# A change to a kernel

A Trainium2 kernel in raw Bass. Each change is traced through the code before it is run; then its result is given, and at the end why.

## The inputs

From the reference program:

~~~python
kernel_name = 'mk_vit_tower_d1_tok_img256_r4_03af98'
~~~

The reference program's inputs, by name, type and shape:

~~~text
x: float32 [4, 1, 1024, 64]
L0_tok_d_gamma_batched: float32 [1024, 1024]
L0_tok_Wq: float32 [64, 64]
L0_tok_bq: float32 [64]
L0_tok_Wk: float32 [64, 64]
L0_tok_bk: float32 [64]
L0_tok_Wv: float32 [64, 64]
L0_tok_bv: float32 [64]
L0_tok_Wo: float32 [64, 64]
L0_tok_bo: float32 [64]
L0_tok_prelu_a: float32 []
L0_attn_qkv_w: float32 [64, 192]
L0_attn_qkv_b: float32 [192]
L0_attn_proj_w: float32 [64, 64]
L0_attn_proj_b: float32 [64]
L0_attn_rpb_table: float32 [127, 8]
L0_ffn_gamma: float32 [64]
L0_ffn_beta: float32 [64]
L0_ffn_Wr: float32 [64, 8]
L0_ffn_br: float32 [8]
L0_ffn_W1: float32 [8, 64, 128]
L0_ffn_b1: float32 [8, 128]
L0_ffn_W2: float32 [8, 128, 64]
L0_ffn_b2: float32 [8, 64]
~~~

## The kernel

This version passes the check below. Parts that the changes do not touch are left out, as marked.

~~~python
import numpy as np
import concourse.bass as bass
from concourse import mybir
from contextlib import ExitStack
def vit_tower_kernel(nc, x_t, gamma_t, tok_pack, aug_pack, wide_pack, b2_rows, rpb_rev, out):
    fp32 = mybir.dt.float32
    bf16 = mybir.dt.bfloat16
    ALU = mybir.AluOpType
    ACT = mybir.ActivationFunctionType
    AX = mybir.AxisListType.X
    P = 128
    D, N_ALL = x_t.shape
    T = gamma_t.shape[0]
    B = N_ALL // T
    NT = T // P
    HALF = T // 2
    NH, RPB = rpb_rev.shape
    DH = D // NH
    G = B * NH
    PARTS = 3
    E = b2_rows.shape[0] // PARTS
    HID = wide_pack.shape[0]
    MAXROW = 96
    RING = 4
    VC = 32
    FW = 2 * P
    CH = 512
    NCH = N_ALL // CH
    KX = 96
    EPS = 1e-5
    SCALE = float(DH) ** -0.5
    LOWEST = -3.0e38
    ds = bass.ds
    qk_scratch = nc.dram_tensor("qk_parts", [PARTS, 2, G * DH, T], bf16).ap()
    v_scratch = nc.dram_tensor("v_padded", [G, P, NT * VC], fp32).ap()
    f_scratch = nc.dram_tensor("bias_parts", [G, PARTS, FW], bf16).ap()
    out_v = out.rearrange("(n p) d -> p n d", p=P)
    ctx = ExitStack()
    with ctx:
        def sb(name, shape, dt):
            return ctx.enter_context(nc.sbuf_tensor(name, shape, dt))
        def sem(name):
            return ctx.enter_context(nc.semaphore(name))
# ... lines 44 to 46 left out
        A = D + 1
# ... lines 48 to 100 left out
        vv_t = sb("vv_t", [P, HALF], fp32)
        hn_t = sb("hn_t", [D + 1, T], fp32)
        qk_h = sb("qk_h", [P, T], bf16)
        qk_rest = sb("qk_rest", [P, T], fp32)
        qk_m = sb("qk_m", [P, T], bf16)
        qk_l = sb("qk_l", [P, T], bf16)
        v_pad = sb("v_pad", [P, NH, NT, VC], fp32)
        q_ring = sb("q_ring", [P, RING, T], bf16)
        k_ring = sb("k_ring", [P, RING, T], bf16)
        x_ring = sb("x_ring", [P, RING, PARTS, P], bf16)
        v_ring = sb("v_ring", [P, RING, NT, VC], fp32)
        probs = sb("probs", [P, 4, T], fp32)
        nmax = sb("nmax", [P, 2, NT], fp32)
        max_rest = sb("max_rest", [P, 2, NT], fp32)
        max_p = sb("max_p", [P, 2, PARTS, NT], bf16)
        max_t = sb("max_t", [PARTS * NT, P], bf16)
        o_t = sb("o_t", [P, 2 * P], fp32)
        o_rec = sb("o_rec", [P, NT], fp32)
        attn = sb("attn", [P, NT, (G + 1) * DH], fp32)
        ao_t = sb("ao_t", [D + 1, 2, T], fp32)
        lg = sb("lg", [P, B * NT, E], fp32)
        lg2 = sb("lg2", [P, B * NT, E], fp32)
        eq = sb("eq", [P, B * NT, E], fp32)
        hot1 = sb("hot1", [P, B * NT, E], fp32)
        hot2 = sb("hot2", [P, B * NT, E], fp32)
        top1 = sb("top1", [P, B * NT], fp32)
        top2 = sb("top2", [P, B * NT], fp32)
        rk = sb("rk", [P, B * NT], fp32)
        gap = sb("gap", [P, B * NT], fp32)
        e_gap = sb("e_gap", [P, B * NT], fp32)
        den = sb("den", [P, B * NT], fp32)
        w_top1 = sb("w_top1", [P, B * NT], fp32)
        w_top2 = sb("w_top2", [P, B * NT], fp32)
        w_full = sb("w_full", [P, B * NT, E], fp32)
        w_rest = sb("w_rest", [P, B * NT, E], fp32)
        w_p = sb("w_p", [P, B * NT, PARTS, E], bf16)
        xn_all = gamma_sb[0:D + 1, 0:N_ALL // T, :].rearrange("p b t -> p (b t)")
# ... lines 138 to 142 left out
        ps = ctx.enter_context(nc.psum_tensor("ps", [P, 8, 512], fp32))
# ... lines 144 to 202 left out
        max_copied = sem("max_copied")
        s2_ready = sem("s2_ready")
        exp_done = [sem(f"exp_done{i}") for i in range(2)]
        pv_done = [sem(f"pv_done{i}") for i in range(4)]
        o_copied = [sem(f"o_copied{u}") for u in range(RING)]
        o_turned = sem("o_turned")
        o_normed = sem("o_normed")
        wt_cleared = sem("wt_cleared")
        ao_turned = sem("ao_turned")
# ... lines 212 to 231 left out
        rec_ready = sem("rec_ready")
# ... lines 233 to 236 left out
        N_OPERANDS = 2 * PARTS + 2
        S1A, S2A, PVB, MISC = 0, 4, 6, 7
        max_ps = ps[:, MISC, :].bitcast(bf16)[0:PARTS * NT, 4 * P:5 * P]
        FIRST_SCORES = {0: 1, 3: 2, 5: 1, 7: 1, 9: 1, 11: 1, 13: 2, 15: 7}
        FIRST_MAXIMA = {0: 1, 5: 1, 8: 2, 10: 4, 14: 1, 15: 7}
        block = ctx.enter_context(nc.Block())
        @block.sync
        def _(sp):
# ... lines 245 to 257 left out
            for b in range(2, B):
                sp.dma_start(x_all[0:D, T * b:T * (b + 1)], x_t[:, T * b:T * (b + 1)]).then_inc(x_loaded[b], 16)
            for counter in (*exp_done, *pv_done, *o_copied, *max_turned, *out_stored):
                sp.sem_inc(counter, 1)
            sp.wait_ge(f_ready, 1)
            for b in range(B):
                sp.dma_start(f_scratch[NH * b:NH * b + NH, :, :], f_p[:, :, :]).then_inc(f_stored, 16)
            def load_head(g, u):
                rows = PARTS * DH
                for i in range(PARTS):
                    q_i = qk_scratch[i, 0, ds(g * DH, DH), :].rearrange("(o d) t -> o d t", o=1)
                    sp.dma_start(q_ring[rows * i:rows * (i + 1), u, :],
                                 q_i.to_broadcast([PARTS, DH, T])).then_inc(operands[u], 16)
                    sp.dma_start(k_ring[rows * i:rows * (i + 1), u, :],
                                 qk_scratch[:, 1, ds(g * DH, DH), :]).then_inc(operands[u], 16)
                f_g = f_scratch[ds(g, 1), :, :]
                sp.dma_start(x_ring[:, u, :, :],
                             bass.AP(tensor=f_g.tensor, offset=f_g.offset, ap=[[1, P], [FW, PARTS], [1, P]])
                             ).then_inc(operands[u], 16)
                sp.dma_start(v_ring[:, u, :, :],
                             v_scratch[ds(g, 1), :, :].rearrange("o p n -> (o p) n")).then_inc(operands[u], 16)
            def send_max_rows(n, u):
                sp.wait_ge(max_copied, n + 1)
                sp.dma_start(q_ring[MAXROW:MAXROW + PARTS, u, :], max_t[:, :]).then_inc(max_rows[u], 16)
            for b in range(B):
                def store_parts(i, parts):
                    for qk in range(2):
                        sp.dma_start(qk_scratch[i, qk, D * b:D * b + D, :],
                                     parts[D * qk:D * qk + D, :]).then_inc(qk_stored[i], 16)
# ... lines 287 to 290 left out
                if b == B - 1:
                    send_max_rows(0, 0)
                sp.wait_ge(v_pad_ready, b + 1)
                sp.dma_start(v_scratch[NH * b:NH * b + NH, :, :].rearrange("h p n -> p h n"),
                             v_pad[:, :, :, :].rearrange("p h m c -> p h (m c)")).then_inc(v_stored, 16)
                sp.wait_ge(qk_l_ready, b + 1)
                store_parts(2, qk_l)
                if b == 0:
                    for i in range(PARTS):
                        sp.wait_ge(qk_stored[i], 2 * 16)
                    sp.wait_ge(v_stored, 16)
                    sp.wait_ge(f_stored, 16 * B)
                    sp.wait_ge(pads_ready, 1)
                    for u in range(RING):
                        load_head(u, u)
            for i in range(PARTS):
                sp.wait_ge(qk_stored[i], 2 * 16 * B)
            sp.wait_ge(v_stored, 16 * B)
            with sp.Fori(0, G // RING - 1) as it:
                for u in range(RING):
                    send_max_rows(it * RING + (u + 1), (u + 1) % RING)
                    sp.wait_ge(o_copied[u], it + 2)
                    load_head(it * RING + (u + RING), u)
            for u in range(RING - 1):
                send_max_rows(G - RING + u + 1, u + 1)
            with sp.Fori(0, NCH // 2) as c2:
                for i in range(2):
                    sp.wait_ge(out_ready, c2 * 2 + (i + 1))
                    sp.dma_start(out_v[:, ds(c2 * (2 * CH // P) + i * (CH // P), CH // P), :],
                                 out_s[:, i, :, :]).then_inc(out_stored[i], 16)
            for i in range(2):
                sp.wait_ge(out_stored[i], 16 * (NCH // 2) + 1)
        @block.gpsimd
        def _(pool):
            seq = [0]
            def after(ins):
                seq[0] += 1
                ins.then_inc(pool_seq, 1)
                pool.wait_ge(pool_seq, seq[0])
            gp = nc.gpsimd
            def ones_where(m, base, pattern, mult):
                return gp.affine_select(out=m, in_=m, compare_op=ALU.not_equal, fill=1.0, base=base,
                                        pattern=pattern, channel_multiplier=mult)
            after(gp.memset(ident[:, :], 0.0))
            ones_where(ident[:, :], 0, [[-1, P]], 1).then_inc(ident_ready, 1)
            for m, value in ((f_diff[:, :], 0.0), (b2_p[:, :, :], 0.0), (q_ring[D:P, :, :], 0.0),
                             (k_ring[D:P, :, :], 0.0), (k_ring[MAXROW:MAXROW + PARTS, :, :], 1.0)):
                after(gp.memset(m, value))
            after(gp.memset(v_pad[:, :, :, :], 0.0))
            after(gp.memset(v_pad[:, :, :, DH:DH + 1], 1.0))
            for m, value in ((o_t[:, :], 1.0), (hn_t[D:D + 1, :], 1.0), (ao_t[D:D + 1, :, :], 1.0)):
                after(gp.memset(m, value))
            gp.memset(flip_b[:, :], 0.0).then_inc(pads_ready, 1)
            pool.wait_ge(pads_ready, 1)
            for m in (ident_b[:, :], pair_sum[:, :], pick[:, :, :]):
                after(gp.memset(m, 0.0))
            after(ones_where(ident_b[:, :], 0, [[-1, P]], 1))
            after(ones_where(flip_b[:, :], 1 - P, [[1, P]], 1))
            for e in range(2):
                after(ones_where(pair_sum[:, :], -D * e, [[-1, D]], 1))
            for i in range(PARTS):
                after(ones_where(pick[:, :, :], -E * i, [[-1, E], [0, HID]], 1))
            gp.memset(ones_done[:, :], 0.0).then_inc(consts_ready, 1)
            pool.wait_ge(tables_ready, 1)
            def power(n):
                par = n % 2
                pool.wait_ge(var_ready, n + 1)
                gp.tensor_tensor(varm[:, par, :], var[:, par, :], inv_d[:, :], ALU.mult).then_inc(vare_ready, 1)
                pool.wait_ge(vare_ready, n * 2 + 1)
                gp.tensor_tensor(vare[:, par, :], varm[:, par, :], eps_s[:, :], ALU.add).then_inc(vare_ready, 1)
                pool.wait_ge(vare_ready, n * 2 + 2)
                return gp.tensor_tensor(rstd[:, par, :], vare[:, par, :], half_pow[:, :], ALU.pow)
            for b in range(B):
                power(b).then_inc(rstd_ready, 1)
            with pool.Fori(0, G // 2) as g2:
                for v in range(2):
                    g = g2 * 2 + v
# ... lines 368 to 371 left out
                    def step(n, ins):
                        ins.then_inc(max_seq, 1)
                        pool.wait_ge(max_seq, k + n)
# ... lines 375 to 387 left out
                def then(ins):
                    step[0] += 1
                    ins.then_inc(shrink_seq, 1)
                    pool.wait_ge(shrink_seq, step[0])
# ... lines 392 to 399 left out
        def _(act):
            A = nc.scalar
            def square(n):
                act.wait_ge(xc_ready, n + 1)
                act.wait_ge(var_ready, n)
                A.activation(sq[:, :, :], xc[:, n % 2, :, :], ACT.Square).then_inc(sq_ready, 1)
            def flat(a, b, rows=P):
                return ps[0:rows, a:b, :].rearrange("p a n -> p (a n)")
            def leave_g(b):
                act.wait_ge(g_projected, b + 1)
                if b >= 2:
                    act.wait_ge(tok_scored, (b - 1) * 2 * NT)
                A.activation(g_t[:, b % 2, :], flat(4, 6, KX), ACT.Copy).then_inc(g_copied, 1)
                act.wait_ge(vt_projected, b + 1)
                act.wait_ge(v_turned, b)
                A.activation(vt_s[:, :], ps[:, 6, :], ACT.Copy).then_inc(vt_copied, 1)
            def leave_v(b):
                act.wait_ge(v_turned, b + 1)
                if b >= 2:
                    act.wait_ge(tok_summed, (b - 1) * 2 * NT)
                A.activation(v_s[:, b % 2, :, :].rearrange("p (j c) d -> p c j d", j=2),
                             ps[:, 7, :].rearrange("p (c j d) -> p c j d", j=2, d=D),
                             ACT.Copy).then_inc(v_copied, 1)
            act.wait_ge(folded, 1)
            act.wait_ge(w_cleared, 1)
            A.activation(wqk[0:D + 1, 0:D + 1], ps[0:D + 1, 3, 0:D + 1], ACT.Copy).then_inc(folded_copied, 1)
            A.activation(wvo[0:D + 1, :], ps[0:D + 1, 3, P:P + D], ACT.Copy).then_inc(folded_copied, 1)
            leave_g(0)
            leave_v(0)
            def max_rows_copy(turned, par, sent, sent_slot):
                act.wait_ge(max_turned[par], turned + 1)
                if sent is not None:
                    act.wait_ge(max_rows[sent_slot], sent)
                A.activation(max_t[:, :], max_ps, ACT.Copy).then_inc(max_copied, 1)
            for b in range(B + 1):
                for u in range(2 * NT):
                    n = b - 1
                    if u == 0 and b > 0:
                        act.wait_ge(tok_summed, b * 2 * NT)
                        act.wait_ge(y_turned, n)
                        A.activation(ret_t[:, :], ps[:, 3, :], ACT.Copy).then_inc(ret_copied, 1)
                    if u == 4 and b + 1 < B:
                        leave_g(b + 1)
# ... lines 443 to 446 left out
                    if u == 10 and b > 0:
                        act.wait_ge(hn_turned, b)
                        act.wait_ge(pads_ready, 1)
                        act.wait_ge(vv_done, n)
                        A.activation(hn_t[0:D, :], flat(4, 6, D), ACT.Copy).then_inc(hn_t_copied, 1)
                    if u == 12 and b > 0:
                        act.wait_ge(qk_done, b)
                        act.wait_ge(tables_ready, 1)
                        act.wait_ge(qk_stored[0], n * 2 * 16)
                        A.activation(qk_h[:, :], flat(6, 8), ACT.Identity,
                                     scale=qk_scale[:, 0:1]).then_inc(qk_h_ready, 1)
                        act.wait_ge(vv_done, b)
                        A.activation(vv_t[:, :], ps[:, 4, :], ACT.Copy).then_inc(vv_copied, 1)
                    if u == 13 and b > 0:
                        act.wait_ge(qk_r_ready, b)
                        act.wait_ge(qk_stored[1], n * 2 * 16)
                        A.activation(qk_m[:, :], qk_rest[:, :], ACT.Copy).then_inc(qk_m_ready, 1)
                        if b == B:
                            max_rows_copy(1, 0, None, None)
                    if u == 14 and b > 0:
                        act.wait_ge(vv_turned, b)
                        act.wait_ge(v_stored, n * 16)
                        for j in range(2):
                            last = A.activation(
                                v_pad[:, :, NT // 2 * j:NT // 2 * (j + 1), 0:DH].rearrange("p h m c -> p m h c"),
                                ps[:, 5, :].rearrange("p (m j h c) -> p j m h c", j=2, h=NH, c=DH)[:, j], ACT.Copy)
                        last.then_inc(v_pad_ready, 1)
            def attend_act(it, last):
                for u in range(RING):
                    g = it * RING + u
                    for s in range(NT):
                        for j in range(2):
                            act.wait_ge(s2_ready, g * (2 * NT) + (2 * s + j + 1))
                            if j == 0:
                                act.wait_ge(pv_done[s % 4], g * (NT // 4) + (s // 4 + 1))
                            A.activation(probs[:, s % 4, HALF * j:HALF * (j + 1)], ps[:, S2A + j, :],
                                         ACT.Exp).then_inc(exp_done[j], 1)
                        if s == 4 and not (last and u == RING - 1):
                            max_rows_copy(it * 2 + (u + 1) // 2 + 1, (u + 1) % 2, it * 16 + 16, u)
                    act.wait_ge(pv_done[3], g * (NT // 4) + (NT // 4 + 1))
                    act.wait_ge(o_turned, g + 1)
                    A.activation(o_t[:, :], ps[:, PVB, 0:2 * P], ACT.Copy).then_inc(o_copied[u], 1)
            with act.Fori(0, G // RING - 1) as it:
                attend_act(it, False)
            attend_act(G // RING - 1, True)
            act.wait_ge(wt_cleared, 2)
            for t in range(B + 1):
                if t < B:
                    act.wait_ge(ao_turned, t + 1)
                    if t >= 2:
                        act.wait_ge(proj_done, t - 1)
                    A.activation(ao_t[0:D, t % 2, :], flat(2 * (t % 2), 2 * (t % 2) + 2, D),
                                 ACT.Copy).then_inc(ao_t_copied, 1)
                    square(B + t)
                if t > 0:
                    b = t - 1
                    act.wait_ge(xn_turned, t)
                    A.activation(xn_all[0:D, T * b:T * (b + 1)], flat(2 * (b % 2), 2 * (b % 2) + 2, D), ACT.Identity,
                                 scale=gam_c, bias=bet_c).then_inc(xn_ready, 1)
            act.wait_ge(gap_ready, 1)
            A.activation(e_gap[:, :], gap[:, :], ACT.Exp).then_inc(e_gap_ready, 1)
            for b in range(B):
                act.wait_ge(w_turned, b + 1)
                A.activation(wt_all[0:PARTS * E, T * b:T * (b + 1)], ps[:, b, :].bitcast(bf16)[0:PARTS * E, 0:T],
                             ACT.Copy).then_inc(w_t_copied, 1)
            def leave_ye(n):
                for k in (2, 3):
                    act.wait_ge(down_done[k], n * 2 + 2)
                act.wait_ge(ffn_done, n)
                A.activation(ye_t[:, :], ps[:, 6, :], ACT.Copy).then_inc(ye_copied, 1)
            def experts_act(c2, first):
                for i in range(2):
                    n = c2 * 2 + i
                    for e2 in range(E // 2):
                        act.wait_ge(up_done, n * (E // 2) + (e2 + 1))
                        if not (first and i == 0 and e2 < 2):
                            act.wait_ge(hid_scaled[(2 * e2 - 3) % 4], n * 2 + e2 // 2)
                        A.activation(hid[:, e2 % 2, :], flat(2 * (e2 % 2), 2 * (e2 % 2) + 2),
                                     ACT.Gelu).then_inc(hid_ready[e2 % 2], 1)
                        if e2 == 0 and not (first and i == 0):
                            leave_ye(n - 1)
            experts_act(0, True)
            with act.Fori(1, NCH // 2) as c2:
                experts_act(c2, False)
            leave_ye(NCH - 1)
        @block.vector
        def _(dve):
            V = nc.vector
            def chain(counter, base):
                count = [0]
                def step(ins):
                    count[0] += 1
                    ins.then_inc(counter, 1)
                    dve.wait_ge(counter, base + count[0])
                return step
            V.memset(wqk[:, :], 0.0)
            V.memset(wvo[:, :], 0.0).then_inc(w_cleared, 1)
            V.memset(x_all[D:KX, 0:T], 1.0).then_inc(x_ones, 1)
            for m, value in ((half_pow, -0.5), (inv_d, 1.0 / D), (eps_s, EPS), (zeros, 0.0)):
                V.memset(m[:, :], value)
            V.memset(qk_scale[0:D, :], SCALE)
            V.memset(qk_scale[D:P, :], 1.0).then_inc(tables_ready, 1)
# ... lines 549 to 566 left out
            def over_d(m):
                return m.rearrange("p (m o) -> p m o", o=1).to_broadcast([P, NT, D])
            def norm_center(src, n):
                par = n % 2
                step = chain(norm_seq, 2 * n)
                step(V.tensor_reduce(mean[:, par, :], src, AX, ALU.add))
                step(V.tensor_scalar(nmean[:, par, :], mean[:, par, :], -1.0 / D, None, ALU.mult))
                V.tensor_tensor(xc[:, par, :, :], src, over_d(nmean[:, par, :]), ALU.add).then_inc(xc_ready, 1)
            def norm_var(n):
                dve.wait_ge(sq_ready, n + 1)
                V.tensor_reduce(var[:, n % 2, :], sq[:, :, :], AX, ALU.add).then_inc(var_ready, 1)
            def norm_scale(n):
                dve.wait_ge(rstd_ready, n + 1)
                dve.wait_ge(xc_ready, n + 1)
                V.tensor_tensor(hn[:, n % 2, :, :], xc[:, n % 2, :, :], over_d(rstd[:, n % 2, :]),
                                ALU.mult).then_inc(hn_ready, 1)
            def row_max(g, s, par):
                dve.wait_ge(s1_ready, g * NT + (s + 1))
                bank = S1A + 2 * (s % 2)
                V.tensor_reduce(nmax[:, par, s:s + 1], ps[:, bank:bank + 2, :].rearrange("p a n -> p (a n)"),
                                AX, ALU.max, negate=True).then_inc(s1_reduced[s % 2], 1)
            first = 0
            for b in range(B + 1):
                n = b - 1
                for u in range(2 * NT):
# ... lines 592 to 600 left out
                    if u == 12 and b == 0:
                        small_tables()
                    for k in range(FIRST_MAXIMA.get(u, 0) if b == B else 0):
                        row_max(first // NT, first % NT, first // NT)
                        first += 1
                    if b == 0:
                        continue
# ... lines 608 to 630 left out
                        dve.wait_ge(qk_m_ready, n)
                        V.scalar_tensor_tensor(out=qk_rest[:, :], in0=ps[:, 6:8, :].rearrange("p a n -> p (a n)"),
                                               scalar=qk_scale[:, 0:1], in1=qk_h[:, :], op0=ALU.mult,
                                               op1=ALU.subtract).then_inc(qk_r_ready, 1)
                    if u == 14:
                        dve.wait_ge(qk_r_ready, b)
                        dve.wait_ge(qk_m_ready, b)
                        dve.wait_ge(qk_stored[2], n * 2 * 16)
                        V.tensor_tensor(qk_l[:, :], qk_rest[:, :], qk_m[:, :], ALU.subtract).then_inc(qk_l_ready, 1)
            def normalize(n):
                dve.wait_ge(o_turned, n + 1)
                o_v = ps[:, MISC, 0:2 * P].rearrange("p (c j x) -> p c j x", c=2, x=VC)
                rec_v = o_rec[:, :].rearrange("p (c j o) -> p c j o", c=2, o=1)
                V.reciprocal(rec_v, o_v[:, :, :, DH:DH + 1]).then_inc(rec_ready, 1)
                dve.wait_ge(rec_ready, n + 1)
                V.tensor_tensor(attn[:, :, ds(n * DH, DH)].rearrange("p (j c) d -> p c j d", c=2),
                                o_v[:, :, :, 0:DH], rec_v.to_broadcast([P, 2, NT // 2, DH]),
                                ALU.mult).then_inc(o_normed, 1)
            def attend_dve(it, last):
                for u in range(RING):
                    g = it * RING + u
                    for s in range(NT):
                        if not (last and u >= RING - 2):
                            if s == 0:
                                dve.wait_ge(max_split, g + 1)
                            row_max(g + 2, s, u % 2)
                        if s == 3:
                            normalize(g)
            with dve.Fori(0, G // RING - 1) as it:
                attend_dve(it, False)
            attend_dve(G // RING - 1, True)
            normalize(G)
            for t in range(B + 1):
                if t < B:
                    h_b = h_all[:, NT * t:NT * (t + 1), :]
                    dve.wait_ge(proj_done, t + 1)
                    V.tensor_tensor(h_b, h_b, ps[:, 4 + t % 2, :].rearrange("p (m d) -> p m d", d=D),
                                    ALU.add).then_inc(res_seq, 1)
                    dve.wait_ge(res_seq, t + 1)
                    norm_center(h_b, B + t)
                    norm_var(B + t)
                if t > 0:
                    norm_scale(B + t - 1)
            def over_e(m):
                return m[:, :].rearrange("p (m o) -> p m o", o=1).to_broadcast([P, B * NT, E])
            step = chain(route_seq, 0)
            dve.wait_ge(routed, B)
            step(V.tensor_copy(lg[:, :, :], ps[:, 6, 0:B * NT * E].rearrange("p (m e) -> p m e", e=E)))
            step(V.tensor_reduce(top1[:, :], lg[:, :, :], AX, ALU.max))
            step(V.tensor_tensor(eq[:, :, :], lg[:, :, :], over_e(top1), ALU.is_equal))
# ... lines 681 to 702 left out
            def residual(n, i, stored):
                dve.wait_ge(ffn_done, n + 1)
                if stored is not None:
                    dve.wait_ge(out_stored[i], stored)
                V.tensor_tensor(out_s[:, i, :, :], ps[:, 7, 0:CH // P * D].rearrange("p (m d) -> p m d", d=D),
                                h_all[:, ds(n * (CH // P), CH // P), :], ALU.add).then_inc(out_ready, 1)
            def experts_dve(c2, first):
                for i in range(2):
                    n = c2 * 2 + i
                    for e in range(E):
                        dve.wait_ge(hid_ready[(e // 2) % 2], n * 2 + (e // 4 + 1))
                        dve.wait_ge(spread_done, n * E + (e + 1))
                        if not (first and i == 0 and e < 4):
                            dve.wait_ge(down_done[e % 4], n * 2 + e // 4)
                        V.tensor_tensor(hid_w[:, e % 4, :], hid[:, (e // 2) % 2, CH * (e % 2):CH * (e % 2 + 1)],
                                        ps[:, 4 + e % 2, :], ALU.mult).then_inc(hid_scaled[e % 4], 1)
                        if e == 3 and not (first and i == 0):
                            residual(n - 1, 1 - i, None if first else c2 * 16 + (1 if i else -15))
            experts_dve(0, True)
            with dve.Fori(1, NCH // 2) as c2:
                experts_dve(c2, False)
            residual(NCH - 1, 1, 16 * (NCH // 2 - 1) + 1)
        @block.tensor
        def _(pe):
            mm = nc.tensor.matmul
            def turn_four(dst_bank, src, done):
                for c in range(NT // 2):
                    last = nc.tensor.transpose(ps[:, dst_bank, P * c:P * (c + 1)], src[:, P * c:P * (c + 1)],
                                               ident[:, :])
                last.then_inc(done, 1)
            def turn(src, bank, done):
                for m in range(NT):
                    c = m % (NT // 2)
                    last = nc.tensor.transpose(ps[0:D, bank + m // (NT // 2), P * c:P * (c + 1)], src(m), ident[:, :])
                last.then_inc(done, 1)
            pe.wait_ge(tok_w_loaded, 16)
            mm(ps[0:D + 1, 3, 0:D + 1], wq_t, wk_t, start=True, stop=True)
            mm(ps[0:D + 1, 3, P:P + D], wv_t, wo_s, start=True, stop=True).then_inc(folded, 1)
            def project(b):
                pe.wait_ge(x_loaded[b], 16)
# ... lines 743 to 754 left out
            def turn_v(b):
                pe.wait_ge(vt_copied, b + 1)
                if b >= 2:
                    pe.wait_ge(y_read, b - 1)
                turn_four(7, vt_s, v_turned)
# ... lines 760 to 763 left out
            def score(at):
                b, u = at // (2 * NT), at % (2 * NT)
                s, j = u // 2, u % 2
                if u == 0:
                    pe.wait_ge(g_copied, b + 1)
                if at >= 3:
                    pe.wait_ge(tok_gated, at - 2)
                mm(ps[:, at % 3, :], x_all[:, T * b + P * s:T * b + P * (s + 1)],
                   g_t[:, b % 2, HALF * j:HALF * (j + 1)], start=True, stop=True).then_inc(tok_scored, 1)
            def retain(at):
                b, u = at // (2 * NT), at % (2 * NT)
                s, j = u // 2, u % 2
                if u == 0:
                    pe.wait_ge(v_copied, b + 1)
                    pe.wait_ge(ret_copied, b)
                pe.wait_ge(tok_gated, at + 1)
                mm(ps[D * j:D * (j + 1), 3, :], v_s[:, b % 2, s, :], gated[:, at % 4, :], start=(s == 0),
                   stop=(s == NT - 1)).then_inc(tok_summed, 1)
            def scores_by_query(g, s, u):
                pe.wait_ge(s1_reduced[s % 2], g * (NT // 2) + s // 2)
                bank = S1A + 2 * (s % 2)
                for j in range(2):
                    last = mm(ps[:, bank + j, :], q_ring[0:MAXROW, u, P * s:P * (s + 1)],
                              k_ring[0:MAXROW, u, HALF * j:HALF * (j + 1)], start=True, stop=(s > 0 or j == 0))
                if s == 0:
                    for i in range(PARTS):
                        last = mm(ps[:, bank + 1, HALF - P:HALF], flip_b[:, :], x_ring[:, u, i, :],
                                  start=False, stop=(i == PARTS - 1))
                last.then_inc(s1_ready, 1)
            def turn_maxima(g, par):
                pe.wait_ge(max_split, g + 1)
                nc.tensor.transpose(max_ps, max_p[:, par, :, :].rearrange("p a m -> p (a m)"),
                                    ident_b[:, :]).then_inc(max_turned[par], 1)
            for at in range(2):
                score(at)
            first = 0
            for b in range(B + 1):
                n = b - 1
                for u in range(2 * NT):
# ... lines 803 to 818 left out
                    if u == 10 and b > 0:
# ... lines 820 to 822 left out
                        pe.wait_ge(v_pad_ready, n)
                        turn(lambda m: hn[:, n % 2, m, :], 4, hn_turned)
                    if u == 12 and b > 0:
                        if n == 0:
# ... lines 827 to 832 left out
                        for j in range(2):
                            last = mm(ps[:, 6 + j, :], qk_w, hn_t[:, HALF * j:HALF * (j + 1)], start=True, stop=True)
                        last.then_inc(qk_done, 1)
                        for j in range(2):
                            last = mm(ps[D * j:D * (j + 1), 4, :], vv_w, hn_t[:, HALF * j:HALF * (j + 1)],
                                      start=True, stop=True)
                        last.then_inc(vv_done, 1)
                    if u == 14 and b > 0:
                        pe.wait_ge(vv_copied, b)
                        turn_four(5, vv_t, vv_turned)
                    for k in range(FIRST_SCORES.get(u, 0) if b == B else 0):
                        if first == 0:
                            pe.wait_ge(consts_ready, 1)
                            pe.wait_ge(tok_gated, B * 2 * NT)
                        if first == 1:
                            pe.wait_ge(ret_copied, B)
                        if first % NT == 0:
                            pe.wait_ge(operands[first // NT], 16 * N_OPERANDS)
                        scores_by_query(first // NT, first % NT, first // NT)
                        first += 1
                    if u == 14 and b == B:
                        pe.wait_ge(qk_r_ready, B)
                        turn_maxima(0, 0)
            pe.wait_ge(qk_r_ready, B)
            pe.wait_ge(v_pad_ready, B)
            def scores_by_key(g, s, u):
                for j in range(2):
                    pe.wait_ge(exp_done[j], g * NT + (s + 1))
                    corner = s == NT - 1 and j == 0
                    last = mm(ps[:, S2A + j, :], k_ring[0:MAXROW + PARTS, u, P * s:P * (s + 1)],
                              q_ring[0:MAXROW + PARTS, u, HALF * j:HALF * (j + 1)], start=True, stop=not corner)
                    if corner:
                        for i in range(PARTS):
                            last = mm(ps[:, S2A, 0:P], x_ring[:, u, i, :], flip_b[:, :], start=False,
                                      stop=(i == PARTS - 1))
                    last.then_inc(s2_ready, 1)
            def values(it, g, m, u):
                if m == 0:
                    pe.wait_ge(o_copied[(u - 1) % RING], it + (2 if u else 1))
                for j in range(2):
                    pe.wait_ge(exp_done[j], g * NT + (m + 2))
                for j in range(4):
                    last = mm(ps[VC * j:VC * (j + 1), PVB, 0:2 * P], v_ring[:, u, m, :],
                              probs[:, m % 4, 2 * P * j:2 * P * (j + 1)], start=(m == 0), stop=(m == NT - 1))
                last.then_inc(pv_done[m % 4], 1)
            def turn_output(n, before, copied, final=False):
                pe.wait_ge(o_copied[before], copied)
                pe.wait_ge(max_copied, G if final else n + 1)
                if final:
                    pe.wait_ge(o_normed, G)
                for c in range(2):
                    last = nc.tensor.transpose(ps[:, MISC, P * c:P * (c + 1)], o_t[:, P * c:P * (c + 1)], ident[:, :])
                last.then_inc(o_turned, 1)
            def attend_pe(it, last):
                for u in range(RING):
                    g = it * RING + u
                    ahead = not (last and u >= RING - 2)
                    pe.wait_ge(max_rows[u], it * 16 + 16)
                    if ahead:
                        pe.wait_ge(operands[(u + 2) % RING],
                                   (it + (u + 2) // RING) * (16 * N_OPERANDS) + 16 * N_OPERANDS)
                    for s in range(NT):
                        scores_by_key(g, s, u)
                        if ahead:
                            scores_by_query(g + 2, s, (u + 2) % RING)
                        if s > 0:
                            values(it, g, s - 1, u)
                        if s == 2:
                            turn_output(g, (u - 1) % RING, it + (2 if u else 1))
                        if s == 4 and not (last and u == RING - 1):
                            pe.wait_ge(o_normed, g + 1)
                            turn_maxima(g + 1, (u + 1) % 2)
                    values(it, g, NT - 1, u)
            with pe.Fori(0, G // RING - 1) as it:
                attend_pe(it, False)
            attend_pe(G // RING - 1, True)
            turn_output(G, RING - 1, G // RING + 1, final=True)
            pe.wait_ge(b2_ready, 1)
            pe.wait_ge(o_normed, G + 1)
            for t in range(B + 1):
                if t < B:
                    if t >= 2:
                        pe.wait_ge(xn_ready, t - 1)
                    turn(lambda m: attn[:, m, D * t + DH:D * (t + 1) + DH], 2 * (t % 2), ao_turned)
                    pe.wait_ge(ao_t_copied, t + 1)
                    if t >= 2:
                        pe.wait_ge(res_seq, t - 1)
                    for m in range(NT):
                        last = mm(ps[:, 4 + t % 2, D * m:D * (m + 1)], ao_t[:, t % 2, P * m:P * (m + 1)], proj_a,
                                  start=True, stop=True)
                    last.then_inc(proj_done, 1)
                if t > 0:
                    b = t - 1
                    pe.wait_ge(hn_ready, B + t)
                    turn(lambda m: hn[:, (B + b) % 2, m, :], 2 * (b % 2), xn_turned)
                    pe.wait_ge(xn_ready, t)
                    for m in range(NT):
                        last = mm(ps[:, 6, E * (NT * b + m):E * (NT * b + m + 1)],
                                  xn_all[:, T * b + P * m:T * b + P * (m + 1)], wr_a, start=True, stop=True)
                    last.then_inc(routed, 1)
            pe.wait_ge(w_split, 1)
            for b in range(B):
# ... lines 935 to 939 left out
            def down(n, e):
                pe.wait_ge(hid_scaled[e % 4], n * 2 + (e // 4 + 1))
                mm(ps[D * (e % 2):D * (e % 2 + 1), 6, :], w2_s[:, e, :], hid_w[:, e % 4, :],
                   start=(e < 2), stop=(e >= E - 2)).then_inc(down_done[e % 4], 1)
            def finish(n, first):
                if not first:
                    pe.wait_ge(out_ready, n)
                pe.wait_ge(ye_copied, n + 1)
                for t in range(CH // P):
                    y_out = ps[:, 7, D * t:D * (t + 1)]
                    for k in range(PARTS):
                        mm(y_out, wt_all[:, ds(n * CH + t * P, P)], b2_p[:, k, :], start=(k == 0), stop=False)
                    last = mm(y_out, ye_t[:, P * t:P * (t + 1)], pair_sum[:, :], start=False, stop=True)
                last.then_inc(ffn_done, 1)
            def experts_pe(c2, first):
                for i in range(2):
                    n = c2 * 2 + i
                    start = first and i == 0
                    for e2 in range(E // 2):
                        if not (start and e2 < 2):
                            pe.wait_ge(hid_ready[e2 % 2], n * 2 + e2 // 2)
                        for k in range(2):
                            last = mm(ps[:, 2 * (e2 % 2) + k, :], w1_a[:, 2 * e2 + k, :], xn_all[:, ds(n * CH, CH)],
                                      start=True, stop=True)
                        last.then_inc(up_done, 1)
                        for e in (2 * e2, 2 * e2 + 1):
                            if not (start and e < 2):
                                pe.wait_ge(hid_scaled[(e - 2) % 4], n * 2 + (e + 2) // 4)
                            mm(ps[:, 4 + e % 2, :], pick[:, e, :], wt_all[:, ds(n * CH, CH)], start=True,
                               stop=True).then_inc(spread_done, 1)
                        for k in range(2):
                            if e2:
                                if e2 == 1 and k == 0 and not start:
                                    pe.wait_ge(ye_copied, n)
                                down(n, 2 * e2 - 2 + k)
                            elif not start:
                                down(n - 1, E - 2 + k)
                        if e2 == 1 and not start:
                            finish(n - 1, first and i == 1)
            experts_pe(0, True)
            with pe.Fori(1, NCH // 2) as c2:
                experts_pe(c2, False)
            for k in range(2):
                down(NCH - 1, E - 2 + k)
            finish(NCH - 1, False)
def kernel(**inputs):
    import concourse.bacc as bacc
    from concourse.bass_utils import run_bass_kernel_spmd
    a = {k: np.asarray(v) for k, v in inputs.items()}
# ... lines 989 to 992 left out
    def aug(w, bias):
        return np.concatenate([w, bias.reshape(1, -1)], axis=0)
# ... lines 995 to 1013 left out
    for name, v in arrays.items():
        v = np.ascontiguousarray(v)
        feeds[name] = v
        args.append(nc.dram_tensor(name, v.shape, mybir.dt.from_np(v.dtype), kind="ExternalInput").ap())
    out = nc.dram_tensor("out", (x.size // x.shape[-1], x.shape[-1]), mybir.dt.float32, kind="ExternalOutput").ap()
# ... lines 1019 to 1022 left out
~~~

## The check

Each version is built for the chip and then run in the instruction-level simulator with its race detector on. The run must end, and the outputs must be finite and agree with the reference within bounds. A version can fail by a data race, a semaphore race, a deadlock, NaN or inf, wrong values, a read of memory that it has not written, or a refusal by the build. The simulator fills memory that was never written with NaN and refuses most reads of bytes that still belong to an earlier tile.

## Change 1, to the kernel above

~~~diff
--- before.py
+++ after.py
@@ -116,7 +116,7 @@
         max_t = sb("max_t", [PARTS * NT, P], bf16)
         o_t = sb("o_t", [P, 2 * P], fp32)
         o_rec = sb("o_rec", [P, NT], fp32)
-        attn = sb("attn", [P, NT, (G + 1) * DH], fp32)
+        attn = sb("attn", [P, NT, G * DH], fp32)
         ao_t = sb("ao_t", [D + 1, 2, T], fp32)
         lg = sb("lg", [P, B * NT, E], fp32)
         lg2 = sb("lg2", [P, B * NT, E], fp32)
@@ -306,13 +306,17 @@
             for i in range(PARTS):
                 sp.wait_ge(qk_stored[i], 2 * 16 * B)
             sp.wait_ge(v_stored, 16 * B)
-            with sp.Fori(0, G // RING - 1) as it:
+            def attend_sp(it, first, last):
                 for u in range(RING):
-                    send_max_rows(it * RING + (u + 1), (u + 1) % RING)
-                    sp.wait_ge(o_copied[u], it + 2)
-                    load_head(it * RING + (u + RING), u)
-            for u in range(RING - 1):
-                send_max_rows(G - RING + u + 1, u + 1)
+                    if not (last and u == RING - 1):
+                        send_max_rows(it * RING + (u + 1), (u + 1) % RING)
+                    if not (first and u == 0) and not (last and u > 0):
+                        sp.wait_ge(o_copied[(u - 1) % RING], it + (2 if u else 1))
+                        load_head(it * RING + (u - 1 + RING), (u - 1) % RING)
+            attend_sp(0, True, False)
+            with sp.Fori(1, G // RING - 1) as it:
+                attend_sp(it, False, False)
+            attend_sp(G // RING - 1, False, True)
             with sp.Fori(0, NCH // 2) as c2:
                 for i in range(2):
                     sp.wait_ge(out_ready, c2 * 2 + (i + 1))
@@ -338,7 +342,7 @@
                 after(gp.memset(m, value))
             after(gp.memset(v_pad[:, :, :, :], 0.0))
             after(gp.memset(v_pad[:, :, :, DH:DH + 1], 1.0))
-            for m, value in ((o_t[:, :], 1.0), (hn_t[D:D + 1, :], 1.0), (ao_t[D:D + 1, :, :], 1.0)):
+            for m, value in ((hn_t[D:D + 1, :], 1.0), (ao_t[D:D + 1, :, :], 1.0)):
                 after(gp.memset(m, value))
             gp.memset(flip_b[:, :], 0.0).then_inc(pads_ready, 1)
             pool.wait_ge(pads_ready, 1)
@@ -471,7 +475,11 @@
                                 v_pad[:, :, NT // 2 * j:NT // 2 * (j + 1), 0:DH].rearrange("p h m c -> p m h c"),
                                 ps[:, 5, :].rearrange("p (m j h c) -> p j m h c", j=2, h=NH, c=DH)[:, j], ACT.Copy)
                         last.then_inc(v_pad_ready, 1)
-            def attend_act(it, last):
+            def output_copy(g, u):
+                act.wait_ge(pv_done[3], g * (NT // 4) + 1)
+                act.wait_ge(o_turned, g - 1)
+                A.activation(o_t[:, :], ps[:, PVB, 0:2 * P], ACT.Copy).then_inc(o_copied[(u - 1) % RING], 1)
+            def attend_act(it, first, last):
                 for u in range(RING):
                     g = it * RING + u
                     for s in range(NT):
@@ -481,14 +489,15 @@
                                 act.wait_ge(pv_done[s % 4], g * (NT // 4) + (s // 4 + 1))
                             A.activation(probs[:, s % 4, HALF * j:HALF * (j + 1)], ps[:, S2A + j, :],
                                          ACT.Exp).then_inc(exp_done[j], 1)
-                        if s == 4 and not (last and u == RING - 1):
+                        if s == 1 and not (first and u == 0):
+                            output_copy(g, u)
+                        if s == 2 and not (last and u == RING - 1):
                             max_rows_copy(it * 2 + (u + 1) // 2 + 1, (u + 1) % 2, it * 16 + 16, u)
-                    act.wait_ge(pv_done[3], g * (NT // 4) + (NT // 4 + 1))
-                    act.wait_ge(o_turned, g + 1)
-                    A.activation(o_t[:, :], ps[:, PVB, 0:2 * P], ACT.Copy).then_inc(o_copied[u], 1)
-            with act.Fori(0, G // RING - 1) as it:
-                attend_act(it, False)
-            attend_act(G // RING - 1, True)
+            attend_act(0, True, False)
+            with act.Fori(1, G // RING - 1) as it:
+                attend_act(it, False, False)
+            attend_act(G // RING - 1, False, True)
+            output_copy(G, 0)
             act.wait_ge(wt_cleared, 2)
             for t in range(B + 1):
                 if t < B:
@@ -646,7 +655,7 @@
                 V.tensor_tensor(attn[:, :, ds(n * DH, DH)].rearrange("p (j c) d -> p c j d", c=2),
                                 o_v[:, :, :, 0:DH], rec_v.to_broadcast([P, 2, NT // 2, DH]),
                                 ALU.mult).then_inc(o_normed, 1)
-            def attend_dve(it, last):
+            def attend_dve(it, first, last):
                 for u in range(RING):
                     g = it * RING + u
                     for s in range(NT):
@@ -654,12 +663,13 @@
                             if s == 0:
                                 dve.wait_ge(max_split, g + 1)
                             row_max(g + 2, s, u % 2)
-                        if s == 3:
-                            normalize(g)
-            with dve.Fori(0, G // RING - 1) as it:
-                attend_dve(it, False)
-            attend_dve(G // RING - 1, True)
-            normalize(G)
+                        if s == 5 and not (first and u == 0):
+                            normalize(g - 1)
+            attend_dve(0, True, False)
+            with dve.Fori(1, G // RING - 1) as it:
+                attend_dve(it, False, False)
+            attend_dve(G // RING - 1, False, True)
+            normalize(G - 1)
             for t in range(B + 1):
                 if t < B:
                     h_b = h_all[:, NT * t:NT * (t + 1), :]
@@ -867,7 +877,7 @@
                                       stop=(i == PARTS - 1))
                     last.then_inc(s2_ready, 1)
             def values(it, g, m, u):
-                if m == 0:
+                if m == 0 and not (isinstance(g, int) and g == 0):
                     pe.wait_ge(o_copied[(u - 1) % RING], it + (2 if u else 1))
                 for j in range(2):
                     pe.wait_ge(exp_done[j], g * NT + (m + 2))
@@ -875,45 +885,54 @@
                     last = mm(ps[VC * j:VC * (j + 1), PVB, 0:2 * P], v_ring[:, u, m, :],
                               probs[:, m % 4, 2 * P * j:2 * P * (j + 1)], start=(m == 0), stop=(m == NT - 1))
                 last.then_inc(pv_done[m % 4], 1)
-            def turn_output(n, before, copied, final=False):
+            def turn_output(before, copied, maxima):
                 pe.wait_ge(o_copied[before], copied)
-                pe.wait_ge(max_copied, G if final else n + 1)
-                if final:
-                    pe.wait_ge(o_normed, G)
+                pe.wait_ge(max_copied, maxima)
                 for c in range(2):
                     last = nc.tensor.transpose(ps[:, MISC, P * c:P * (c + 1)], o_t[:, P * c:P * (c + 1)], ident[:, :])
                 last.then_inc(o_turned, 1)
-            def attend_pe(it, last):
+            def attend_pe(it, first, last):
                 for u in range(RING):
                     g = it * RING + u
                     ahead = not (last and u >= RING - 2)
+                    start, end = first and u == 0, last and u == RING - 1
                     pe.wait_ge(max_rows[u], it * 16 + 16)
                     if ahead:
                         pe.wait_ge(operands[(u + 2) % RING],
                                    (it + (u + 2) // RING) * (16 * N_OPERANDS) + 16 * N_OPERANDS)
                     for s in range(NT):
                         scores_by_key(g, s, u)
+                        if s == 1 and not start:
+                            values(it, g - 1, NT - 1, (u - 1) % RING)
                         if ahead:
                             scores_by_query(g + 2, s, (u + 2) % RING)
-                        if s > 0:
-                            values(it, g, s - 1, u)
-                        if s == 2:
-                            turn_output(g, (u - 1) % RING, it + (2 if u else 1))
-                        if s == 4 and not (last and u == RING - 1):
-                            pe.wait_ge(o_normed, g + 1)
+                        if s == 0 and not start:
+                            values(it, g - 1, NT - 2, (u - 1) % RING)
+                        if s > 1:
+                            values(it, g, s - 2, u)
+                        if s == 1 and not end:
+                            if not (first and u < 2):
+                                pe.wait_ge(o_normed, g - 1)
                             turn_maxima(g + 1, (u + 1) % 2)
-                    values(it, g, NT - 1, u)
-            with pe.Fori(0, G // RING - 1) as it:
-                attend_pe(it, False)
-            attend_pe(G // RING - 1, True)
-            turn_output(G, RING - 1, G // RING + 1, final=True)
+                        if s == 4 and end:
+                            pe.wait_ge(o_normed, g - 1)
+                        if s == 4 and not start:
+                            turn_output((u - 1) % RING, it + (2 if u else 1), G if end else g + 2)
+            attend_pe(0, True, False)
+            with pe.Fori(1, G // RING - 1) as it:
+                attend_pe(it, False, False)
+            attend_pe(G // RING - 1, False, True)
+            for m in (NT - 2, NT - 1):
+                values(G // RING - 1, G - 1, m, RING - 1)
+            pe.wait_ge(o_normed, G - 1)
+            turn_output(RING - 1, G // RING + 1, G)
             pe.wait_ge(b2_ready, 1)
-            pe.wait_ge(o_normed, G + 1)
+            pe.wait_ge(o_normed, G)
             for t in range(B + 1):
                 if t < B:
                     if t >= 2:
                         pe.wait_ge(xn_ready, t - 1)
-                    turn(lambda m: attn[:, m, D * t + DH:D * (t + 1) + DH], 2 * (t % 2), ao_turned)
+                    turn(lambda m: attn[:, m, D * t:D * (t + 1)], 2 * (t % 2), ao_turned)
                     pe.wait_ge(ao_t_copied, t + 1)
                     if t >= 2:
                         pe.wait_ge(res_seq, t - 1)
~~~

### Trace

Step 1. Hunks in order.
- `attn` shrinks from `(G + 1) * DH` to `G * DH` columns.
- SP: the ring loop becomes `attend_sp(it, first, last)`. Reloads move one head later in program order (`operands`, `o_copied`, `max_copied`, `max_rows`).
- Pool: the memset of `o_t` goes.
- ACT: `output_copy` (PVB bank 6 to `o_t`) moves to s == 1 of the next head; `max_rows_copy` moves from s == 4 to s == 2.
- DVE: `normalize(g - 1)` at s == 5 replaces `normalize(g)` at s == 3, and the dummy head is gone.
- PE: `values` lags two tiles instead of one; `turn_maxima` moves to s == 1 and `turn_output` to s == 4; tail waits and `attn` columns are renumbered.

Step 2. Constants. HALF is a 512-column bank, so T = 1024 and NT = 8. `FIRST_SCORES` sums to 16, two heads of 8. SP gives `exp_done`, `pv_done`, `o_copied` and `max_turned` one start increment each.

Step 3. Is the accumulation in bank 6 still in order? In head g, s = 0 issues `values(g-1, 6)`, s = 1 issues `values(g-1, 7)`, and s = 2..7 issue m = 0..5 of head g. The tail issues m = 6, 7 of G-1 with slot RING - 1 = 3. Every m occurs once, in order. `start=(m == 0)` of head g comes after m = 7 of head g-1. Each of the four outputs owns one quadrant, so their zero regions are separate, as the Trainium skill's PSUM page defines them.

Step 4. Can `values(g, 0)` overwrite bank 6 before ACT reads it? `output_copy(g, u)` waits `pv_done[3] >= 2g + 1`. Slot 3 gains two per head, so after head g-1 it is 1 + 2g, exact. The copy raises `o_copied[(u-1)%4]`: for u > 0 to it + 2, for u = 0 to it + 1. `values` at m = 0 waits `it + (2 if u else 1)`. Closed by that wait. Head 0 skips it, as nothing was accumulated; bank 6's older readers are behind `pe.wait_ge(qk_r_ready, B)`.

Step 5. `probs` slots. Exp of (g, s) waits `pv_done[s % 4] >= 2g + s//4 + 1`. For s = 2, that is `values(g-1, 6)`, issued at s = 0. For s = 3, `values(g-1, 7)`, issued at s = 1. For s = 4, `values(g, 0)`, issued at s = 2, before the key scores of s = 4. For s = 7, m = 3, issued at s = 5. Reuse is guarded, and each provider is ahead in PE's order.

Step 6. `o_t`. With the memset gone, does anyone read it unwritten? `turn_output` now runs only under `not start`, first in head 1 with `o_copied[0] >= 2`. The copy fills `[P, 2 * P]`, and the four outputs of 32 rows cover all 128 partitions over 256 columns. Overwrite: `output_copy` waits `o_turned >= g - 1`, the turns of heads 0..g-2; head 1 waits for 0. The tail `output_copy(G, 0)` waits G-1, reached by the turn in head G-1. Sound.

Step 7. Bank 7 is shared by `o_turned` columns, `max_ps`, DVE reads and ACT reads; a pair of engines there at once would collide. `turn_maxima(g+1)` at s = 1 waits `o_normed >= g - 1`, meaning heads 0..g-2 are normalized. The latest turn before it is head g-2's, in head g-1. Heads 0 and 1 skip the wait: no output has been turned yet. Is ACT's earlier read of `max_ps` finished? PE waited `max_rows[u] >= it*16 + 16`, and that DMA followed `max_copied`.

Step 8. Next, `turn_output` at s = 4 waits `max_copied >= g + 2`: heads 0..g+1 copied, the last at ACT's s = 2 of this head. At the end head it waits G, all copied, and `o_normed >= g - 1` stands in for the missing `turn_maxima` wait. The final turn waits `o_normed >= G - 1` and `o_copied[3] >= G//4 + 1`; the last copy gives (G/4 - 1) + 2. DVE `normalize(g-1)` waits `o_turned >= g`. ACT's following `max_ps` read comes after a turn_maxima that waited `o_normed >= g`. All users of bank 7 are serialized.

Step 9. Deadlock in a middle head? PE s = 1: key scores, m = 7, query scores, turn_maxima (needs `max_split >= g + 2`; head g+1's maxima were reduced during head g-1). ACT s = 1 needs m = 7, already issued. ACT s = 2 needs turn_maxima and `max_rows[u]`, which PE already required on entering the head. PE s = 2 needs ACT's s = 1 copy. PE s = 4 needs ACT's s = 2. DVE reaches `normalize` after `row_max(g+2, 5)`, whose scores follow the turn; PE needs that result only in the next head's s = 1. No cycle is visible. Pool lines 368 to 371 and 375 to 387 are left out, so its exact waits are unseen.

Step 10. SP. Trip 0 loads heads 4, 5, 6 at u = 1, 2, 3; a middle trip's u = 0 loads `it*4 + 3` into slot 3 (trip 1: head 7); the last trip loads only G-1. No head is missed or repeated. The wait on `o_copied` of head g-1 puts the reload after its m = 7, and PE's key scores of that head precede m = 7 in PE order, where matmuls complete in order. `send_max_rows` covers heads 1..G-1, the last at u = 2. Head g+3 is requested in head g, and PE wants it at entry to head g+1: available. Rows 96..98 of slot (u+1)%4 were last read in head g-3, before `max_copied` g+2 could arrive.

Step 11. `max_t`: the early copy waits for `max_rows[u]` of head g's DMA; the `turned` count 2*it + (u+1)//2 + 1, plus one, matches the parity count with its start increment. Same arguments as before, only earlier.

Step 12. `attn`: `normalize(n)` writes columns n*DH for n = 0..G-1, within G*DH. The reader uses `D * t:D * (t + 1)`, the matching unshifted block, after `o_normed >= G`. DVE calls: g-1 for g = 1..G-1, then G-1, G in all. A looped `ds` with it*4 - 1 starts at it = 1, so at 3; `h_all[:, ds(n * (CH // P), ...)]` with n = c2*2 - 1 already builds in that form.

Step 13. Tail: banks 0-3 were last read by `row_max`, before the final `normalize`; banks 4-5 by exps that `values` of G-1 waited for; bank 6 by the copy that the final turn waited for. The PE waits cover them.

Step 14. Weighing. No fault was found in the printed lines. The riskiest new access is the early `turn_maxima` into bank 7 beside DVE's `normalize`; `pe.wait_ge(o_normed, g - 1)` closes it. The remaining doubt is the hidden pool code and the race detector's view of the peeled loops. The forecast is a pass.

Verdict before the run: it passes the check (chance of passing: 88 in 100).

### Result

The version passed the check.

## Why change 1 passed

A near version failed with a data race:

~~~text
PsumBankConflict: PSUM bank conflict (core 0): PE WRITE(ps) and the earlier DVE READ(ps) both use PSUM bank 7, partitions 0-31, and nothing orders them: the earlier instruction is DVE instruction #449 and engine PE is only synchronized with DVE instructions through #447.
Prior Instruction I-2354 : DVE TensorTensor wait:S[rec_ready]>=30 out=[dt.float32@attn_set+232:[[2048, 128], [256, 2], [512, 4], [1, 8]]] in=[dt.float32@ps_set+3584:[[4096, 128], [32, 8], [1, 8]], dt.float32@o_rec_set:[[8, 128], [1, 8], [0, 8]]] op=AluOpType.mult  update:S[o_normed]++1
[cut]
~~~

From that version to this one:

~~~diff
--- before.py
+++ after.py
@@ -915,4 +915,6 @@
                                 pe.wait_ge(o_normed, g - 1)
                             turn_maxima(g + 1, (u + 1) % 2)
+                        if s == 4 and end:
+                            pe.wait_ge(o_normed, g - 1)
                         if s == 4 and not start:
                             turn_output((u - 1) % RING, it + (2 if u else 1), G if end else g + 2)
~~~

The easiest place to break is PSUM bank 7, `MISC`. PE writes both `max_ps` and the turned output there, and DVE and ACT read them. In ordinary heads the wait `pe.wait_ge(o_normed, g - 1)` before `turn_maxima(g + 1, ...)` orders both PE writes after the normalization of heads 0 to g - 2. The last head skips `turn_maxima` under `not end`, so it skips that wait too.

The message's numbers fix the case. `attn_set+232` and `rec_ready>=30` give head 29 with DH 8, and the row of 256 columns gives G = 32. Head 30 last waited for `o_normed` 29, which covers heads 0 to 28. In head 31, `turn_output` then writes bank 7 while `normalize(29)` may still read it. The message names the DVE read; that the PE write is this `turn_output` is likely, since the printed part does not identify it.

The two added lines wait for `o_normed` 30 at s == 4 of the end head, which covers `normalize(29)`. The final turn waits for `G - 1`.

The deciding rule is stated by the message: two engines used one bank and partition range, and nothing ordered them. The Trainium skill's PSUM page says such simultaneous use raises a collision on the chip. The chip itself is not run.

The trace in hindsight. The forecast was right. Step 8 decided it: it saw that at the end head "`o_normed >= g - 1` stands in for the missing `turn_maxima` wait", which is the line the near version lacks. With G = 32 the waits come to 30 there and 31 for the final turn. Step 9 left the pool code unseen (the lines around `step` and `then`); the pass settles its doubt about a deadlock, and the doubt about the race detector and the peeled loops, for the simulator only. Step 14 named the early `turn_maxima` as the riskiest access, with the same wait text; the near failure lay in the end head's `turn_output` instead, which step 8 had covered.

To carry over. When a wait that guards a shared PSUM bank sits under a condition that the last iteration skips, check that every other write to that bank in that iteration has its own wait for the other engine's reads.
